# A change to a kernel

A Trainium2 kernel in raw Bass. Each change is traced through the code before it is run; then its result is given, and at the end why.

## The inputs

From the reference program:

~~~python
kernel_name = 'mk_decoder_preln_d1_seqx_r8_d7a0a1'
~~~

The reference program's inputs, by name, type and shape:

~~~text
x: float32 [8, 128, 512]
ctx_4096: float32 [8, 128, 512]
mask_BxSxS2_bk0: bool [8, 128, 128]
L0_attn_A_log: float32 [512, 16]
L0_attn_D: float32 [512]
L0_attn_x_proj_w: float32 [48, 512]
L0_attn_dt_proj_w: float32 [512, 16]
L0_attn_dt_proj_b: float32 [512]
L0_xattn_position_bias: float32 [32, 128, 128]
L0_xattn_ln_weight: float32 [512]
L0_xattn_w_q: float32 [4096, 512]
L0_xattn_w_k: float32 [4096, 512]
L0_xattn_w_v: float32 [4096, 512]
L0_xattn_w_out: float32 [512, 4096]
L0_ffn_W: float32 [512, 512]
L0_ffn_b: float32 [512]
L0_ffn_A: float32 [16, 16, 512]
L0_ffn_B: float32 [16, 512, 16]
L0_ffn_probs: float32 [16]
~~~

## The kernel

This version passes the check below. Parts that the changes do not touch are left out, as marked.

~~~python
from contextlib import ExitStack
import concourse.bass as bass
from concourse import mybir
F32 = mybir.dt.float32
F32R = mybir.dt.float32r
BF16 = mybir.dt.bfloat16
U8 = mybir.dt.uint8
ALU = mybir.AluOpType
ACT = mybir.ActivationFunctionType
AX_X = mybir.AxisListType.X
P = 128
B = 8
S = 128
D = 512
C = D // P
T = B * S
H = 32
N = 16
R = 16
RX = R + 2 * N
G = 4
NG = H // G
HB = B // 2
HT = HB * S
KP = 2 * G
STEPS = 2 * H
TRI = 3
NSTEP = N * C
E = 16
ER = E * 16 // P
WARM = 24
KY = 6
KZ = 10
SUMS = 2 * G + B
SPAN = 16
LEAD = 4
PER = 10
EPS = 1e-5
MASKED = -1e30
def decoder_layer(nc, a):
    k_dram = nc.dram_tensor("k_scratch", (STEPS, P, HT), F32, kind="Internal").ap()
    v_dram = nc.dram_tensor("v_scratch", (STEPS, P, HT), F32, kind="Internal").ap()
    xp_dram = nc.dram_tensor("xp_scratch", (2, N, T), F32, kind="Internal").ap()
    v_dram_g = v_dram.rearrange("(q h) p x -> q p h x", h=G)
    with ExitStack() as whole:
        def sb(stack, name, shape, dt=F32, side="left"):
            return stack.enter_context(nc.sbuf_tensor(name, shape, dt, side=side))
        acc = whole.enter_context(nc.psum_tensor("acc", [P, 4, 512], F32))
        misc = whole.enter_context(nc.psum_tensor("misc", [P, 4, 512], F32))
        psQ, psS, psT, psO = (misc[:, i, :] for i in range(4))
        b_ps = [bank.rearrange("p a t -> p (a t)") for bank in (acc[:, 2:4, :], misc[:, 0:2, :])]
        h_ps = misc[:, 2:4, :].rearrange("p a t -> p (a t)")
        base = sb(whole, "base", [P, B, D])
        ident = sb(whole, "ident", [P, P])
        maskadd = sb(whole, "maskadd", [P, B, S], BF16)
        anykey = sb(whole, "anykey", [P, B])
        lnw = sb(whole, "lnw", [P, C])
        stats = sb(whole, "stats", [P, B, 6])
        mv = sb(whole, "mv", [P, B, 2])
        var = sb(whole, "var", [P, 2 * B])
        rstd = sb(whole, "rstd", [P, 2 * B])
        tmp8 = sb(whole, "tmp8", [P, 2 * B])
        with ExitStack() as low:
            ctx_hi = sb(low, "ctx_hi", [P, C, T], F32R, "right")
            ctx_lo = sb(low, "ctx_lo", [P, C, T], F32R, "right")
            wraw = sb(low, "wraw", [P, C, G * P], F32, "right")
            wk_hi = sb(low, "wk_hi", [P, C, G * P], F32R, "right")
            wk_lo = sb(low, "wk_lo", [P, C, G * P], F32R, "right")
            wv_hi = sb(low, "wv_hi", [P, C, G * P], F32R, "right")
            wv_lo = sb(low, "wv_lo", [P, C, G * P], F32R, "right")
            kst = [sb(low, f"kst{i}", [P, HT], F32, "right") for i in range(2)]
            vst = [sb(low, f"vst{i}", [P, G, 2, P], F32, "right") for i in range(2)]
        with ExitStack() as tail:
            zf_hi = sb(tail, "zf_hi", [P, C, T], F32R, "right")
            zf_lo = sb(tail, "zf_lo", [P, C, T], F32R, "right")
            ffn_w = sb(tail, "ffn_w", [P, C, D], F32, "right")
            weff_hi = sb(tail, "weff_hi", [P, C, D], F32R, "right")
            weff_lo = sb(tail, "weff_lo", [P, C, D], F32R, "right")
            ea_sb = sb(tail, "ea_sb", [P, ER, D], F32, "right")
            eb_sb = sb(tail, "eb_sb", [P, ER, D], F32, "right")
            eprob = sb(tail, "eprob", [P, ER], F32, "right")
            ffn_b = sb(tail, "ffn_b", [P, D], F32, "right")
            xn = sb(tail, "xn", [P, B, D], F32, "right")
        with ExitStack() as scan:
            dt_ = sb(scan, "dt_", [P, C, T])
            u = sb(scan, "u", [P, C, T])
            bc = [sb(scan, f"bc{i}", [P, 2, T]) for i in range(TRI)]
            dA = [sb(scan, f"dA{i}", [P, B, S]) for i in range(2)]
            y = sb(scan, "y", [P, C, T])
            w = sb(scan, "w", [P, C, T])
            negA = sb(scan, "negA", [P, C, N])
            dskip = sb(scan, "dskip", [P, C])
            dtb = sb(scan, "dtb", [P, C])
            xpw = sb(scan, "xpw", [P, C, RX])
            dtw = sb(scan, "dtw", [R, D])
            maskraw = sb(scan, "maskraw", [P, B, S], U8)
        pair = range(2)
        z_hi = sb(whole, "z_hi", [P, C, T], F32R)
        z_lo = sb(whole, "z_lo", [P, C, T], F32R)
        wq_raw = [sb(whole, f"wq_raw{i}", [P, C, P]) for i in pair]
        wq_hi = [sb(whole, f"wq_hi{i}", [P, C, P], F32R) for i in pair]
        wq_lo = [sb(whole, f"wq_lo{i}", [P, C, P], F32R) for i in pair]
        wo_raw = [sb(whole, f"wo_raw{i}", [P, D]) for i in pair]
        wo_hi = [sb(whole, f"wo_hi{i}", [P, D], F32R) for i in pair]
        wo_lo = [sb(whole, f"wo_lo{i}", [P, D], F32R) for i in pair]
        k_sb = [sb(whole, f"k_sb{i}", [P, HT]) for i in pair]
        v_sb = [sb(whole, f"v_sb{i}", [P, HB, P]) for i in pair]
        q_sb = [sb(whole, f"q_sb{i}", [P, HT]) for i in pair]
        prob = [sb(whole, f"prob{i}", [P, HB, S]) for i in pair]
        pt_sb = [sb(whole, f"pt_sb{i}", [P, HB, S]) for i in pair]
        bias = [sb(whole, f"bias{i}", [P, S]) for i in pair]
        bm = [sb(whole, f"bm{i}", [P, HB, S]) for i in pair]
# ... lines 113 to 120 left out
        def sem(name):
            return whole.enter_context(nc.semaphore(name))
# ... lines 123 to 127 left out
        xp_stored = sem("xp_stored")
        bc_in = [sem(f"bc_in{i}") for i in range(TRI)]
        wq_in = [sem(f"wq_in{i}") for i in pair]
        wo_in = [sem(f"wo_in{i}") for i in pair]
# ... lines 132 to 142 left out
        sp_max, sp_abs, sp_exp = sem("sp_max"), sem("sp_abs"), sem("sp_exp")
        sp_log, sp_rest, sp_done, u_done = sem("sp_log"), sem("sp_rest"), sem("sp_done"), sem("u_done")
        a_exp, a_neg = sem("a_exp"), sem("a_neg")
        y_ready, da_free, da_ready = sem("y_ready"), sem("da_free"), sem("da_ready")
        y0_done, b_ready = sem("y0_done"), sem("b_ready")
        dbx_done, prod_done = sem("dbx_done"), sem("prod_done")
        yt_ps, x1_done, zn_done, zt_ps = sem("yt_ps"), sem("x1_done"), sem("zn_done"), sem("zt_ps")
        z_hi_done, z_lo_done = sem("z_hi_done"), sem("z_lo_done")
# ... lines 151 to 161 left out
        dve_chain = sem("dve_chain")
# ... lines 163 to 177 left out
        def known(g):
            return isinstance(g, int)
        def runs(g):
            return not known(g) or 0 <= g < STEPS
        def in_count(g, p, n):
            return n * (g // 2 + 1) if known(g) else n // 2 * (g - p) + n
        @block.sync
        def _(sp):
# ... lines 186 to 194 left out
            def k_store(g, j):
                sp.wait_ge(k_evac, KP * g + j + 1)
                sp.dma_start(k_dram[H * (j % 2) + G * g + j // 2], kst[j % 2][:]).then_inc(k_stored[j % 2], 16)
            def v_store(g, q):
                sp.wait_ge(v_evac, B * g + 2 * q + 2)
                sp.dma_start(v_dram_g[NG * (q // 2) + g, :, :, 2 * P * (q % 2):2 * P * (q % 2 + 1)],
                             vst[q % 2][:, :, :, :].rearrange("p h b d -> p h (b d)")).then_inc(v_stored[q % 2], 16)
            def load_w(w_of_group, c):
                sp.dma_start(wraw[:, c], w_of_group[:, c]).then_inc(wraw_in, 16)
            def k_group(g, more, start=3):
                for j in range(KP):
                    k_store(g, j)
                    if more and start <= j < start + C:
                        if j == start:
                            sp.wait_ge(w_lo_done, 2 * g + 1)
                        load_w(a["wk"][g + 1], j - start)
            def v_group(g, more):
                for q in range(4):
                    v_store(g, q)
                    if more and 1 <= q < 3:
                        if q == 1:
                            sp.wait_ge(w_lo_done, 2 * g + 2)
                        for c in range(2 * (q - 1), 2 * q):
                            load_w(a["wv"][g + 1], c)
# ... lines 219 to 229 left out
            def load_wq(h, p):
                sp.dma_start(wq_raw[p][:], a["wq"][h]).then_inc(wq_in[p], 16)
            def load_kb(g, h, p):
                sp.dma_start(k_sb[p][:], k_dram[g]).then_inc(kb_in[p], 16)
                sp.dma_start(bias[p][:], a["pbias"][h]).then_inc(kb_in[p], 16)
            for j in range(KY):
                k_store(NG - 1, j)
            sp.wait_ge(y_ready, NSTEP)
            for g in range(2):
                load_wq(g, g)
# ... lines 240 to 248 left out
            def head(g, half):
                return g % H if known(g) else g - H * half
# ... lines 251 to 289 left out
        def _(pe):
            def three(out, w_hi, w_lo, m_hi, m_lo, first, last):
                pe.matmul(out, w_hi, m_hi, start=first, stop=False)
                pe.matmul(out, w_hi, m_lo, start=False, stop=False)
                return pe.matmul(out, w_lo, m_hi, start=False, stop=last)
            def k_part(j, bank, c):
                hd, half = slice(j // 2 * P, (j // 2 + 1) * P), slice(j % 2 * HT, (j % 2 + 1) * HT)
                return three(acc[:, bank], wk_hi[:, c, hd], wk_lo[:, c, hd], ctx_hi[:, c, half], ctx_lo[:, c, half],
                             c == 0, c == C - 1)
            def k_sum(g, j):
                if j < 2:
                    pe.wait_ge(v_evac, B * g + j - 1)
                else:
                    pe.wait_ge(k_evac, KP * g + j - 1)
                for c in range(C):
                    mm = k_part(j, j % 2, c)
                mm.then_inc(k_done, 1)
            def v_sum(g, b):
                if b < 2:
                    pe.wait_ge(k_evac, KP * g + KP - 1 + b)
                else:
                    pe.wait_ge(v_evac, B * g + b - 1)
                tok = slice(b * S, (b + 1) * S)
                for c in range(C):
                    mm = three(acc[:, b % 2], ctx_hi[:, c, tok], ctx_lo[:, c, tok], wv_hi[:, c], wv_lo[:, c],
                               c == 0, c == C - 1)
                mm.then_inc(v_done, 1)
# ... lines 317 to 332 left out
            def k_sum_0(j):
                pe.wait_ge(k_evac, j - 3 if j < 6 else j - 1)
                for c in range(C):
                    mm = k_part(j, j % 2, c)
                mm.then_inc(k_done, 1)
            def dt_proj(c):
                if c >= 2:
                    pe.wait_ge(sp_abs, c - 1)
                for half in range(2):
                    mm = pe.matmul(misc[:, 2 * (c % 2) + half], dtw[:, c * P:(c + 1) * P],
                                   xp_sb[0:R, half * HT:(half + 1) * HT], start=True, stop=True)
                mm.then_inc(dt_ps, 1)
            def x_chunk(c):
                if c >= 2:
                    pe.wait_ge(xt_evac, c)
                for b in range(B):
                    if c == 0:
                        pe.wait_ge(ln1_done, b + 1)
                    mm = pe.transpose(misc[:, 2 * min(c, 1) + b // HB, b % HB * S:(b % HB + 1) * S],
                                      w_tok[:, b, c * P:(c + 1) * P], ident[:])
                mm.then_inc(xt_ps, 1)
            def x_proj(c):
                pe.wait_ge(xt_evac, c + 1)
                for half in range(2):
                    mm = pe.matmul(misc[0:RX, half], xpw[:, c], y[:, c, half * HT:(half + 1) * HT],
                                   start=(c == 0), stop=(c == C - 1))
                if c == C - 1:
                    mm.then_inc(xp_ps, 1)
# ... lines 361 to 383 left out
            def k_group(g, js):
                pe.wait_ge(w_lo_done, 2 * g)
                for j in js:
                    k_sum(g, j)
            def v_group(g, bs=range(B)):
                pe.wait_ge(w_lo_done, 2 * g + 1)
                for b in bs:
                    v_sum(g, b)
# ... lines 392 to 394 left out
            def last_sums(js):
                for j in js:
                    if j in (0, KP):
                        pe.wait_ge(w_lo_done, 2 * (NG - 1) + j // KP)
                    if j < KP:
                        k_sum(NG - 1, j)
                    else:
                        v_sum(NG - 1, j - KP)
            last_sums(range(KY))
            pe.wait_ge(y_ready, NSTEP)
            for b in range(B):
                if b >= 4:
# ... lines 407 to 422 left out
            def weff_sum_of(c):
                if c == 0:
                    pe.wait_ge(eb_done, ER)
                    pe.wait_ge(q_evac, STEPS)
                else:
                    pe.wait_ge(weff_sum, c)
                for e in range(ER):
                    mm = pe.matmul(psQ, ea_sb[:, e, c * P:(c + 1) * P], eb_sb[:, e], start=(e == 0), stop=(e == ER - 1))
                mm.then_inc(weff_ps, 1)
            def f_input(half, *free):
                bank = acc if half else misc
                for c in range(C):
                    pe.wait_ge(*free[c])
                    for b in range(HB):
                        if c == 0:
                            pe.wait_ge(ln3_done, half * HB + b + 1)
                        mm = pe.transpose(bank[:, c, b * S:(b + 1) * S], xn[:, half * HB + b, c * P:(c + 1) * P], ident[:])
                    mm.then_inc(zf_ps, 1)
            def step(g, par, half):
                p = par % 2
                if known(g) and STEPS <= g <= STEPS + 1:
                    weff_sum_of(2 * (g - STEPS))
                if known(g) and g == STEPS + 2:
                    f_input(0, (weff_sum, C), (sb_done, STEPS), (pt_evac, STEPS), (ot_lo_done, STEPS))
                if runs(g):
# ... lines 448 to 462 left out
                if runs(g - 1):
# ... lines 464 to 470 left out
                    mm.then_inc(s_done, 1)
                if known(g) and STEPS <= g <= STEPS + 1:
                    weff_sum_of(2 * (g - STEPS) + 1)
                if runs(g - 3):
                    h = (g - 3) % H if known(g) else 1
                    q = 1 - p
                    if known(g) and g == 3:
                        pe.wait_ge(k_evac, KP * NG)
                        pe.wait_ge(v_evac, B * NG)
                    pe.wait_ge(ot_lo_done, g - 2)
                    pe.wait_ge(wo_lo_done, g - 2)
                    for b in range(HB):
                        tok = slice(b * S, (b + 1) * S)
                        if known(g) and g - 3 == H:
                            pe.wait_ge(x2_done, b + 1)
                        mm = three(acc[:, b], ot_hi[q][:, tok], ot_lo[q][:, tok], wo_hi[q][:], wo_lo[q][:],
                                   h == 0, h == H - 1)
                    mm.then_inc(o_done, 1)
# ... lines 489 to 496 left out
            def behind(g):
                if g == 1:
                    last_sums(range(KZ + C, SUMS))
            pipeline(pe, step, behind)
            for half in range(2):
                if half:
                    f_input(1, *((x2_done, HB + c + 1) for c in range(C)))
                for b in range(half * HB, (half + 1) * HB):
# ... lines 505 to 507 left out
                    for c in range(C):
                        if b == half * HB:
                            if not half:
                                pe.wait_ge(weff_lo_done, c + 1)
                            pe.wait_ge(zf_lo_done, C * half + c + 1)
                        mm = three(misc[:, b % HB], zf_hi[:, c, tok], zf_lo[:, c, tok], weff_hi[:, c], weff_lo[:, c],
                                   c == 0, c == C - 1)
                    mm.then_inc(f_done, 1)
        @block.scalar
        def _(act):
            def inverse_root(n, part):
                act.wait_ge(ln_var, n)
                act.activation(tmp8[:, part], var[:, part], ACT.Ln).then_inc(ln_log, 1)
                act.wait_ge(ln_log, n)
                act.activation(rstd[:, part], tmp8[:, part], ACT.Exp, scale=-0.5).then_inc(ln_exp, 1)
            def split_w(m, hi):
                act.wait_ge(wraw_in, 16 * C * m)
                act.activation(hi[:], wraw[:], ACT.Copy).then_inc(w_hi_done, 1)
            def k_copy(g, j, first=False):
                act.wait_ge(k_done, KP * g + j + 1)
                if not first or j >= 2:
                    act.wait_ge(k_stored[j % 2], 16 * (KP // 2 * g + j // 2))
                bank = j if first and j < 4 else j % 2
                act.activation(kst[j % 2][:], acc[:, bank], ACT.Copy).then_inc(k_evac, 1)
            def v_copy(g, b, first=False):
                act.wait_ge(v_done, B * g + b + 1)
                q = b // 2
                if not first or q >= 2:
                    act.wait_ge(v_stored[q % 2], 16 * (2 * g + q // 2))
                act.activation(vst[q % 2][:, :, b % 2], acc[:, b % 2].rearrange("p (h d) -> p h d", d=P),
                               ACT.Copy).then_inc(v_evac, 1)
            def dA_exp(n, c):
                act.wait_ge(da_free, C * n + c + 1)
                act.activation(dA[c % 2][:, :, 1:S], dt_[:, c].rearrange("p (b s) -> p b s", s=S)[:, :, 1:S],
                               ACT.Exp, scale=negA[:, c, n:n + 1]).then_inc(da_ready, 1)
            def load_bc(n):
                if n >= TRI:
                    act.wait_ge(prod_done, C * (n - TRI + 1))
                    act.wait_ge(b_ready, n - TRI + 1)
                elif n == 2:
                    act.wait_ge(sp_done, C)
                act.dma_start(bc[n % TRI][:], xp_dram[:, n].partition_broadcast(P)).then_inc(bc_in[n % TRI], 16)
            def b_copy(n):
                act.wait_ge(bc_in[n % TRI], 16 * (n // TRI + 1))
                if n >= 2:
                    act.wait_ge(dbx_done, C * (n - 1))
                act.activation(b_ps[n % 2], bc[n % TRI][:, 0], ACT.Copy).then_inc(b_ready, 1)
            def exps(done, upto):
                for j in range(done, upto):
                    n, c = j // C, j % C
                    dA_exp(n, c)
                    if c == 2 and n + 2 < N:
                        load_bc(n + 2)
                    if c == 3 and n + 1 < N:
                        b_copy(n + 1)
                return max(done, upto)
            def due(s):
                return min(NSTEP, max(0, LEAD + PER * s // SPAN))
            for c in range(C):
                act.wait_ge(ctx_in[c], 32)
                act.activation(wk_hi[:, c], wraw[:, c], ACT.Copy).then_inc(wk_hi_0, 1)
                act.activation(ctx_hi[:, c], ctx_raw[:, c], ACT.Copy).then_inc(ctx_hi_done, 1)
            act.wait_ge(ident_done, 1)
            act.activation(anykey[:, 0:1], ident[:, 0:1], ACT.Ln, bias=1.0)
            for j in range(2):
                k_copy(0, j, True)
            inverse_root(1, slice(0, B))
            for j in range(2, 5):
                k_copy(0, j, True)
            split_w(1, wv_hi)
            k_copy(0, 5, True)
            def x_copy(c):
                act.wait_ge(xt_ps, c + 1)
                act.activation(y[:, c].rearrange("p (h t) -> p h t", t=HT), misc[:, 2 * min(c, 1):2 * min(c, 1) + 2],
                               ACT.Copy).then_inc(xt_evac, 1)
            x_copy(0)
            x_copy(1)
            k_copy(0, 6, True)
            x_copy(2)
            x_copy(3)
            act.wait_ge(params_in, 16 * 7)
            act.activation(negA[:], negA[:], ACT.Exp).then_inc(a_exp, 1)
            act.wait_ge(a_exp, 1)
            act.activation(negA[:], negA[:], ACT.Copy, scale=-1.0).then_inc(a_neg, 1)
            act.wait_ge(xp_ps, 1)
            act.activation(xp_sb[0:RX, :].rearrange("p (h t) -> p h t", t=HT), misc[0:RX, 0:2], ACT.Copy).then_inc(xp_evac, 1)
            act.wait_ge(xp_evac, 1)
            act.dma_start(xp_dram.rearrange("a n t -> (a n) t"), xp_sb[R:RX, :]).then_inc(xp_stored, 16)
# ... lines 596 to 598 left out
            def softplus_exp(c):
                act.wait_ge(sp_max, c + 1)
                act.activation(w[:, c].rearrange("p (h t) -> p h t", t=HT), misc[:, 2 * (c % 2):2 * (c % 2) + 2], ACT.Abs,
                               bias=dtb[:, c:c + 1]).then_inc(sp_abs, 1)
                act.wait_ge(sp_abs, c + 1)
                act.activation(w[:, c], w[:, c], ACT.Exp, scale=-1.0).then_inc(sp_exp, 1)
            def softplus_log(c):
                act.wait_ge(sp_exp, c + 1)
                act.activation(u[:, c], w[:, c], ACT.Ln, bias=1.0).then_inc(sp_log, 1)
            for n in range(2):
                act.wait_ge(xp_stored, 16)
                load_bc(n)
            softplus_exp(0)
            softplus_exp(1)
# ... lines 613 to 620 left out
            v_copy(0, 3, True)
            b_copy(0)
            act.wait_ge(a_neg, 1)
            emitted = exps(0, 2)
            for c in range(C):
                act.wait_ge(u_done, c + 1)
                act.activation(y[:, c], y[:, c], ACT.Copy, scale=dskip[:, c:c + 1]).then_inc(y0_done, 1)
            for b in range(4, B):
                emitted = exps(emitted, due(b - B))
                v_copy(0, b, True)
            for g in range(1, NG):
                for i in range(SUMS if g < NG - 1 else KZ - 2):
                    if i == 1:
                        act.wait_ge(v_done, B * g)
                        split_w(2 * g + 1, wv_hi)
                    if i == KP and g < NG - 1:
                        act.wait_ge(k_done, KP * g + KP)
                        split_w(2 * g + 2, wk_hi)
                    emitted = exps(emitted, due(SPAN * (g - 1) + i))
                    if i < KP:
                        k_copy(g, i)
                    else:
                        v_copy(g, i - KP)
            def last_copies(js):
                for j in js:
                    if j < KP:
                        k_copy(NG - 1, j)
                    else:
                        v_copy(NG - 1, j - KP)
            inverse_root(2, slice(0, 2 * B))
            last_copies(range(KZ - 2, KZ))
            def split_wq(g, p):
                act.wait_ge(wq_in[p], in_count(g, p, 16))
                if not known(g) or g > 1:
                    act.wait_ge(q_done, g - 1)
                act.activation(wq_hi[p][:], wq_raw[p][:], ACT.Copy).then_inc(wq_hi_done, 1)
            def split_wo(g, p):
                act.wait_ge(wo_in[p], in_count(g, p, 16))
                if not known(g) or g > 1:
                    act.wait_ge(o_done, g - 1)
                act.activation(wo_hi[p][:], wo_raw[p][:], ACT.Copy).then_inc(wo_hi_done, 1)
            def z_split(c):
                act.wait_ge(zt_ps, c + 1)
                act.activation(z_hi[:, c].rearrange("p (h t) -> p h t", t=HT), misc[:, 2 * (c % 2):2 * (c % 2) + 2], ACT.Copy,
                               scale=lnw[:, c:c + 1]).then_inc(z_hi_done, 1)
            for c in range(C):
# ... lines 667 to 669 left out
            def step(g, par, half):
                p = par % 2
                if runs(g):
                    act.wait_ge(q_done, g + 1)
                    if not known(g) or g > 1:
                        act.wait_ge(s_done, g - 1)
                    act.activation(q_sb[p][:], psQ, ACT.Copy).then_inc(q_evac, 1)
                if runs(g) and runs(g + 1):
                    split_wq(g + 1, 1 - p)
                if runs(g - 2):
                    split_wo(g - 2, p)
                if known(g) and g == STEPS + 1:
                    high_weff(range(2, 3))
                if runs(g - 1):
                    q = 1 - p
                    act.wait_ge(mx_done, g)
                    for b in range(HB):
                        last = act.activation(prob[q][:, b], prob[q][:, b], ACT.Exp, bias=negm[q][:, b:b + 1],
                                              accum_out=psum[q][:, b:b + 1])
                    last.then_inc(exp_done, 1)
                if runs(g - 2):
                    act.wait_ge(pv_done, g - 1)
                    if not known(g) or g > 3:
                        act.wait_ge(o_done, g - 3)
                    act.activation(ot_hi[p][:], psO, ACT.Copy).then_inc(ot_hi_done, 1)
                if known(g) and g == STEPS - 2:
                    inverse_root(3, slice(0, HB))
                if known(g) and g == STEPS:
                    high_weff(range(2))
            def high_weff(cs):
                for c in cs:
                    act.wait_ge(weff_sum, c + 1)
                    act.activation(weff_hi[:, c], ffn_w[:, c], ACT.Copy).then_inc(weff_hi_done, 1)
            def behind(g):
                if g == 1:
                    last_copies(range(KZ + C, SUMS))
            pipeline(act, step, behind)
            high_weff(range(3, C))
            for half in range(2):
                bank = acc if half else misc
                for c in range(C):
                    act.wait_ge(zf_ps, C * half + c + 1)
                    act.activation(zf_hi[:, c, half * HT:(half + 1) * HT], bank[:, c], ACT.Copy).then_inc(zf_hi_done, 1)
                if half == 0:
                    inverse_root(4, slice(HB, B))
        @block.vector
        def _(dve):
            links = [0]
            def link(ins):
                links[0] += 1
                ins.then_inc(dve_chain, 1)
                dve.wait_ge(dve_chain, links[0])
            def moments(tile, bs):
                for b in bs:
                    last = dve.bn_stats(stats[:, b], tile[:, b])
                link(last)
                for b in bs:
                    last = dve.bn_aggr(mv[:, b], stats[:, b])
                link(last)
            def refine(n, part):
                dve.wait_ge(ln_exp, n)
                link(dve.tensor_tensor(tmp8[:, part], rstd[:, part], rstd[:, part], ALU.mult))
                link(dve.tensor_tensor(tmp8[:, part], tmp8[:, part], var[:, part], ALU.mult))
                link(dve.tensor_scalar(tmp8[:, part], tmp8[:, part], -0.5, 1.5, ALU.mult, ALU.add))
                link(dve.tensor_tensor(rstd[:, part], rstd[:, part], tmp8[:, part], ALU.mult))
            def norm(out, tile, b):
                return dve.tensor_scalar(out, tile, mv[:, b, 0:1], rstd[:, b:b + 1], ALU.subtract, ALU.mult)
            for c in range(C):
                dve.wait_ge(ctx_hi_done, c + 1)
                dve.tensor_tensor(ctx_lo[:, c], ctx_raw[:, c], ctx_hi[:, c].bitcast(F32), ALU.subtract).then_inc(ctx_lo_done, 1)
            everyone = slice(0, B)
            for i in range(2):
                dve.wait_ge(x_in[i], 16)
                moments(w_tok, range(HB * i, HB * (i + 1)))
            dve.tensor_scalar(var[:, 0:B], mv[:, :, 1], EPS, None, ALU.add).then_inc(ln_var, 1)
            refine(1, everyone)
            for b in range(B):
                norm(w_tok[:, b], w_tok[:, b], b).then_inc(ln1_done, 1)
            dve.wait_ge(params_in, 16 * 7)
            dve.tensor_scalar(maskadd[:], maskraw[:], 1.0, -MASKED, ALU.subtract, ALU.mult).then_inc(mask_done, 1)
            dve.tensor_reduce(anykey[:], maskraw[:], AX_X, ALU.max).then_inc(mask_done, 1)
            def softplus_max(c):
                dve.wait_ge(dt_ps, c + 1)
                dve.tensor_scalar(dt_[:, c].rearrange("p (h t) -> p h t", t=HT), misc[:, 2 * (c % 2):2 * (c % 2) + 2],
                                  dtb[:, c:c + 1], 0.0, ALU.add, ALU.max).then_inc(sp_max, 1)
            def rest_of_one(c):
                e, v = w[:, c], v_tile[c]
                dve.wait_ge(sp_exp, c + 1)
                link(dve.tensor_scalar(v, e, 1.0, -1.0, ALU.add, ALU.add))
                dve.tensor_tensor(v, e, v, ALU.subtract).then_inc(sp_rest, 1)
            def softplus_sum(c):
                v = v_tile[c]
                dve.wait_ge(sp_rest, c + 1)
                dve.wait_ge(sp_log, c + 1)
                link(dve.tensor_tensor(v, v, u[:, c], ALU.add))
                dve.tensor_tensor(dt_[:, c], dt_[:, c], v, ALU.add).then_inc(sp_done, 1)
            v_tile = [dA[c][:, :, :].rearrange("p b s -> p (b s)") for c in range(2)] + [bc[2][:, c] for c in range(2)]
            softplus_max(0)
            softplus_max(1)
            rest_of_one(0)
            softplus_max(2)
            rest_of_one(1)
            softplus_max(3)
            rest_of_one(2)
            rest_of_one(3)
            for c in range(C):
                softplus_sum(c)
                if c < 2:
                    dve.wait_ge(sp_done, c + 1)
                    dve.memset(dA[c][:, :, 0:1], 0.0).then_inc(da_free, 1)
            for c in range(C):
                dve.wait_ge(sp_done, c + 1)
                dve.tensor_tensor(u[:, c], dt_[:, c], y[:, c], ALU.mult).then_inc(u_done, 1)
            def dbx(n, c):
                j = C * n + c
                if c == 0:
                    dve.wait_ge(b_ready, n + 1)
                if n == 0:
                    dve.wait_ge(u_done, c + 1)
                if j:
                    dve.wait_ge(prod_done, j)
                dve.tensor_tensor(h_ps, u[:, c], b_ps[n % 2], ALU.mult).then_inc(dbx_done, 1)
            def scan_step(n, c):
                j = C * n + c
                dve.wait_ge(da_ready, j + 1)
                dve.wait_ge(dbx_done, j + 1)
                dve.tensor_tensor_scan(h_ps, dA[c % 2][:, :, :].rearrange("p b s -> p (b s)"), h_ps, 0.0,
                                       ALU.mult, ALU.add).then_inc(da_free, 1)
            def times_c(n, c):
                j = C * n + c
                if c == 0:
                    dve.wait_ge(bc_in[n % TRI], 16 * (n // TRI + 1))
                if n:
                    dve.wait_ge(y_ready, j - C + 1)
                dve.wait_ge(da_free, j + 3)
                dve.tensor_tensor(w[:, c], h_ps, bc[n % TRI][:, 1], ALU.mult).then_inc(prod_done, 1)
            for n in range(N):
                for c in range(C):
                    dbx(n, c)
                    scan_step(n, c)
                    times_c(n, c)
            dve.wait_ge(x_again, 16)
            for b in range(B):
                dve.wait_ge(yt_ps, b + 1)
                dve.tensor_tensor(base[:, b], base[:, b], misc[:, b % 4], ALU.add).then_inc(x1_done, 1)
                if b:
                    dve.wait_ge(x1_done, b)
                    dve.bn_stats(stats[:, b - 1], base[:, b - 1])
            dve.wait_ge(x1_done, B)
            link(dve.bn_stats(stats[:, B - 1], base[:, B - 1]))
            for b in range(B):
                last = dve.bn_aggr(mv[:, b], stats[:, b])
            link(last)
            dve.tensor_scalar(var[:, 0:B], mv[:, :, 1], EPS, None, ALU.add)
            dve.tensor_scalar(var[:, B:2 * B], mv[:, :, 1], 1.0 + EPS, EPS * EPS, ALU.mult, ALU.add).then_inc(ln_var, 1)
            refine(2, slice(0, 2 * B))
            for b in range(B):
                dve.tensor_scalar(w_tok[:, b], base[:, b], mv[:, b, 0:1], rstd[:, B + b:B + b + 1], ALU.subtract,
                                  ALU.mult).then_inc(zn_done, 1)
            link(dve.tensor_tensor(tmp8[:, 0:B], mv[:, :, 0], rstd[:, 0:B], ALU.mult))
            link(dve.tensor_scalar(tmp8[:, B:2 * B], rstd[:, 0:B], 1.0, None, ALU.add))
            for b in range(B):
                last = dve.tensor_scalar(base[:, b], base[:, b], tmp8[:, B + b:B + b + 1], tmp8[:, b:b + 1], ALU.mult,
                                         ALU.subtract)
            link(last)
            for c in range(C):
                dve.wait_ge(z_hi_done, c + 1)
                dve.scalar_tensor_tensor(z_lo[:, c].rearrange("p (h t) -> p h t", t=HT), misc[:, 2 * (c % 2):2 * (c % 2) + 2],
                                         lnw[:, c:c + 1], z_hi[:, c].bitcast(F32).rearrange("p (h t) -> p h t", t=HT),
                                         ALU.mult, ALU.subtract).then_inc(z_lo_done, 1)
            def step(g, par, half):
                p = par % 2
                if runs(g - 2):
# ... lines 843 to 845 left out
                    dve.wait_ge(rec_done, g - 1)
                    dve.tensor_tensor(rec[p][:], rec[p][:], anykey[:, sh * HB:(sh + 1) * HB], ALU.mult).then_inc(recv_done, 1)
                    dve.wait_ge(recv_done, g - 1)
                    dve.tensor_tensor(prob[p][:], prob[p][:], rec[p][:, :].unsqueeze(2).to_broadcast([P, HB, S]),
                                      ALU.mult).then_inc(p_ready, 1)
                    if known(g) and g >= STEPS:
                        sum_weff(2 * (g - STEPS))
                    dve.wait_ge(t_done, g - 1)
# ... lines 854 to 856 left out
                if runs(g - 1):
# ... lines 858 to 860 left out
                    if not known(g) or g > 2:
                        dve.wait_ge(t_done, g - 2)
                    dve.tensor_tensor(prob[q][:], psS.rearrange("p (b k) -> p b k", k=S), bm[q][:], ALU.add).then_inc(sb_done, 1)
                    dve.wait_ge(sb_done, g)
                    dve.tensor_reduce(negm[q][:], prob[q][:], AX_X, ALU.max, negate=True).then_inc(mx_done, 1)
                if known(g):
                    if g - 3 == H - 1:
# ... lines 868 to 881 left out
            def add_sums(half):
                dve.wait_ge(o_done, (half + 1) * H)
                for b in range(HB):
                    dve.tensor_tensor(base[:, half * HB + b], base[:, half * HB + b], acc[:, b], ALU.add).then_inc(x2_done, 1)
            def sum_weff(c):
                dve.wait_ge(weff_ps, c + 1)
                dve.tensor_tensor(ffn_w[:, c], ffn_w[:, c], psQ, ALU.add).then_inc(weff_sum, 1)
            def low_weff(cs):
                for c in cs:
                    dve.wait_ge(weff_hi_done, c + 1)
                    dve.tensor_tensor(weff_lo[:, c], ffn_w[:, c], weff_hi[:, c].bitcast(F32), ALU.subtract).then_inc(weff_lo_done, 1)
            def moments_3(half):
                part = slice(half * HB, (half + 1) * HB)
                dve.wait_ge(x2_done, (half + 1) * HB)
                moments(base, range(half * HB, (half + 1) * HB))
                dve.tensor_scalar(var[:, part], mv[:, part, 1], EPS, None, ALU.add).then_inc(ln_var, 1)
            def norm_3(bs):
                if bs[0] % HB == 0:
                    refine(3 + bs[0] // HB, slice(bs[0], bs[0] + HB))
                for b in bs:
                    norm(xn[:, b], base[:, b], b).then_inc(ln3_done, 1)
            def f_split(half):
                bank = acc if half else misc
                for c in range(C):
                    dve.wait_ge(zf_hi_done, C * half + c + 1)
                    dve.tensor_tensor(zf_lo[:, c, half * HT:(half + 1) * HT], bank[:, c],
                                      zf_hi[:, c, half * HT:(half + 1) * HT].bitcast(F32), ALU.subtract).then_inc(zf_lo_done, 1)
            def finish(bs):
                for b in bs:
                    dve.wait_ge(bias_added, b + 1)
                    dve.wait_ge(f_done, b + 1)
                    dve.tensor_tensor(base[:, b], base[:, b], misc[:, b % HB], ALU.add).then_inc(out_ready, 1)
            pipeline(dve, step)
            low_weff(range(2, C))
            f_split(0)
            add_sums(1)
            moments_3(1)
            norm_3(range(HB, B))
            finish(range(2))
            f_split(1)
            finish(range(2, B))
        @block.gpsimd
        def _(pool):
            pool.memset(ident[:], 0.0).then_inc(ident_set, 1)
            pool.wait_ge(ident_set, 1)
            pool.affine_select(out=ident[:], in_=ident[:], compare_op=ALU.not_equal, fill=1.0, base=0,
                               pattern=[[-1, P]], channel_multiplier=1).then_inc(ident_done, 1)
            for c in range(C):
                pool.wait_ge(wk_hi_0, c + 1)
                pool.tensor_tensor(wk_lo[:, c], wraw[:, c], wk_hi[:, c].bitcast(F32), ALU.subtract).then_inc(wk_lo_0, 1)
            def low_w(m, hi, lo):
                pool.wait_ge(w_hi_done, m)
                pool.tensor_tensor(lo[:], wraw[:], hi[:].bitcast(F32), ALU.subtract).then_inc(w_lo_done, 1)
            def add_y(j):
                c = j % C
                if j < C:
                    pool.wait_ge(y0_done, c + 1)
                pool.wait_ge(prod_done, j + 1)
                pool.tensor_tensor(y[:, c], y[:, c], w[:, c], ALU.add).then_inc(y_ready, 1)
            low_w(1, wv_hi, wv_lo)
            low_w(2, wk_hi, wk_lo)
            added = 0
            for m in range(3, 2 * NG):
                for j in range(added, LEAD + PER * (m - 3) // 2):
                    add_y(j)
                added = LEAD + PER * (m - 3) // 2
                low_w(m, wv_hi if m % 2 else wk_hi, wv_lo if m % 2 else wk_lo)
            for j in range(added, NSTEP):
                add_y(j)
            def low_wq(g, p):
                pool.wait_ge(wq_hi_done, g + 1)
                pool.tensor_tensor(wq_lo[p][:], wq_raw[p][:], wq_hi[p][:].bitcast(F32), ALU.subtract).then_inc(wq_lo_done, 1)
            low_wq(0, 0)
            def step(g, par, half):
                p = par % 2
                if runs(g) and runs(g + 1):
                    low_wq(g + 1, 1 - p)
                if runs(g):
                    sh = g // H if known(g) else half
                    if known(g) and g == 0:
                        pool.wait_ge(mask_done, 1)
                    pool.wait_ge(kb_in[p], in_count(g, p, 32))
                    if not known(g) or g >= 2:
                        pool.wait_ge(sb_done, g - 1)
                    pool.tensor_tensor(bm[p][:], bias[p][:, :].unsqueeze(1).to_broadcast([P, HB, S]),
                                       maskadd[:, sh * HB:(sh + 1) * HB], ALU.add).then_inc(bm_done, 1)
                if runs(g - 2):
                    pool.wait_ge(wo_hi_done, g - 1)
                    pool.tensor_tensor(wo_lo[p][:], wo_raw[p][:], wo_hi[p][:].bitcast(F32), ALU.subtract).then_inc(wo_lo_done, 1)
            def step_and_tail(g, par, half):
                step(g, par, half)
                if known(g) and g == H:
                    pool.wait_ge(ffn_in, 16 * 6)
                    for e in range(ER):
                        pool.tensor_scalar(eb_sb[:, e], eb_sb[:, e], eprob[:, e:e + 1], 1.0, ALU.mult, ALU.mult).then_inc(eb_done, 1)
                if known(g) and STEPS <= g <= STEPS + 1:
                    add_bias(0, range(2 * (g - STEPS), 2 * (g - STEPS) + 2))
            def add_bias(half, bs):
                pool.wait_ge(ln3_done, (half + 1) * HB)
                for b in bs:
                    b += half * HB
                    pool.tensor_tensor(base[:, b], base[:, b], ffn_b[:], ALU.add).then_inc(bias_added, 1)
            pipeline(pool, step_and_tail)
            add_bias(1, range(HB))
def kernel(**inputs):
# ... lines 987 to 990 left out
    def chunks(m):
        m = np.asarray(m)
        return m.reshape(m.shape[0] // P, P, -1).transpose(1, 0, 2)
    def groups(m, heads):
        m = np.asarray(m)
        return m.reshape(H // heads, heads * P, C, P).transpose(0, 3, 2, 1)
    arrays = {
        "x": x,
# ... lines 999 to 1019 left out
    for name, v in arrays.items():
        v = np.ascontiguousarray(v)
        given[f"in_{name}"] = v
        a[name] = nc.dram_tensor(f"in_{name}", v.shape, mybir.dt.from_np(v.dtype), kind="ExternalInput").ap()
    a["out"] = nc.dram_tensor("out_x", x.shape, F32, kind="ExternalOutput").ap()
    decoder_layer(nc, a)
    r = run(nc, [given], core_ids=[0])
    return r.results[0]["out_x"]
~~~

## The check

Each version is built for the chip and then run in the instruction-level simulator with its race detector on. The run must end, and the outputs must be finite and agree with the reference within bounds. A version can fail by a data race, a semaphore race, a deadlock, NaN or inf, wrong values, a read of memory that it has not written, or a refusal by the build. The simulator fills memory that was never written with NaN and refuses most reads of bytes that still belong to an earlier tile. The race detector takes semaphore waits and drains, with what follows from them, as order. Queue order serves between TensorE's matmuls and transposes, except in the row-tile case below; on another engine it does not order a compute instruction's write after an earlier compute instruction's read, whatever the distance. It also counts as data races, when nothing orders them, two engines on one PSUM bank and 32-partition quadrant, reads included; two matmuls from different row tiles of one tiling mode into one bank and quadrant; and two Pool instructions in which different Q7 cores both read or both write the same 16 partitions, the cores being counted from each operand's start partition. A wait on an engine's compute instruction covers its earlier compute instructions. Most reads of SBUF or PSUM bytes last written under another tensor's name are refused, padding included.

## Change 1, to the kernel above

~~~diff
--- before.py
+++ after.py
@@ -25,7 +25,8 @@
 KP = 2 * G
 STEPS = 2 * H
 TRI = 3
-NSTEP = N * C
+PAIRS = C // 2
+NSTEP = N * PAIRS
 E = 16
 ER = E * 16 // P
 WARM = 24
@@ -35,6 +36,7 @@
 SPAN = 16
 LEAD = 4
 PER = 10
+ADDED = 2
 EPS = 1e-5
 MASKED = -1e30
 def decoder_layer(nc, a):
@@ -48,8 +50,8 @@
         acc = whole.enter_context(nc.psum_tensor("acc", [P, 4, 512], F32))
         misc = whole.enter_context(nc.psum_tensor("misc", [P, 4, 512], F32))
         psQ, psS, psT, psO = (misc[:, i, :] for i in range(4))
-        b_ps = [bank.rearrange("p a t -> p (a t)") for bank in (acc[:, 2:4, :], misc[:, 0:2, :])]
-        h_ps = misc[:, 2:4, :].rearrange("p a t -> p (a t)")
+        b_ps = acc[:, 2:4, :].rearrange("p a t -> p (a t)")
+        h_ps = misc[:, :, :].rearrange("p a t -> p (a t)")
         base = sb(whole, "base", [P, B, D])
         ident = sb(whole, "ident", [P, P])
         maskadd = sb(whole, "maskadd", [P, B, S], BF16)
@@ -85,7 +87,7 @@
             dt_ = sb(scan, "dt_", [P, C, T])
             u = sb(scan, "u", [P, C, T])
             bc = [sb(scan, f"bc{i}", [P, 2, T]) for i in range(TRI)]
-            dA = [sb(scan, f"dA{i}", [P, B, S]) for i in range(2)]
+            dA = [sb(scan, f"dA{i}", [P, 2, B, S]) for i in range(2)]
             y = sb(scan, "y", [P, C, T])
             w = sb(scan, "w", [P, C, T])
             negA = sb(scan, "negA", [P, C, N])
@@ -536,33 +538,36 @@
                     act.wait_ge(v_stored[q % 2], 16 * (2 * g + q // 2))
                 act.activation(vst[q % 2][:, :, b % 2], acc[:, b % 2].rearrange("p (h d) -> p h d", d=P),
                                ACT.Copy).then_inc(v_evac, 1)
-            def dA_exp(n, c):
-                act.wait_ge(da_free, C * n + c + 1)
-                act.activation(dA[c % 2][:, :, 1:S], dt_[:, c].rearrange("p (b s) -> p b s", s=S)[:, :, 1:S],
+            def dA_exp(k, i):
+                n, c = k // PAIRS, k % PAIRS * 2 + i
+                if k < PAIRS:
+                    act.wait_ge(sp_done, c + 1)
+                act.wait_ge(da_free, k + 1)
+                act.activation(dA[k % 2][:, i, :, 1:S], dt_[:, c].rearrange("p (b s) -> p b s", s=S)[:, :, 1:S],
                                ACT.Exp, scale=negA[:, c, n:n + 1]).then_inc(da_ready, 1)
             def load_bc(n):
                 if n >= TRI:
-                    act.wait_ge(prod_done, C * (n - TRI + 1))
+                    act.wait_ge(prod_done, PAIRS * (n - TRI + 1))
                     act.wait_ge(b_ready, n - TRI + 1)
                 elif n == 2:
                     act.wait_ge(sp_done, C)
                 act.dma_start(bc[n % TRI][:], xp_dram[:, n].partition_broadcast(P)).then_inc(bc_in[n % TRI], 16)
             def b_copy(n):
                 act.wait_ge(bc_in[n % TRI], 16 * (n // TRI + 1))
-                if n >= 2:
-                    act.wait_ge(dbx_done, C * (n - 1))
-                act.activation(b_ps[n % 2], bc[n % TRI][:, 0], ACT.Copy).then_inc(b_ready, 1)
+                if n >= 1:
+                    act.wait_ge(dbx_done, PAIRS * n)
+                act.activation(b_ps, bc[n % TRI][:, 0], ACT.Copy).then_inc(b_ready, 1)
             def exps(done, upto):
-                for j in range(done, upto):
-                    n, c = j // C, j % C
-                    dA_exp(n, c)
-                    if c == 2 and n + 2 < N:
-                        load_bc(n + 2)
-                    if c == 3 and n + 1 < N:
-                        b_copy(n + 1)
+                for e in range(done, upto):
+                    k, n = e // 2, e // (2 * PAIRS)
+                    dA_exp(k, e % 2)
+                    if n and e % (2 * PAIRS) == 1:
+                        b_copy(n)
+                        if n + 1 < N:
+                            load_bc(n + 1)
                 return max(done, upto)
             def due(s):
-                return min(NSTEP, max(0, LEAD + PER * s // SPAN))
+                return min(2 * NSTEP, max(0, LEAD + PER * s // SPAN))
             for c in range(C):
                 act.wait_ge(ctx_in[c], 32)
                 act.activation(wk_hi[:, c], wraw[:, c], ACT.Copy).then_inc(wk_hi_0, 1)
@@ -763,7 +768,7 @@
                 dve.wait_ge(sp_log, c + 1)
                 link(dve.tensor_tensor(v, v, u[:, c], ALU.add))
                 dve.tensor_tensor(dt_[:, c], dt_[:, c], v, ALU.add).then_inc(sp_done, 1)
-            v_tile = [dA[c][:, :, :].rearrange("p b s -> p (b s)") for c in range(2)] + [bc[2][:, c] for c in range(2)]
+            v_tile = [dA[c][:, 0].rearrange("p b s -> p (b s)") for c in range(2)] + [bc[2][:, c] for c in range(2)]
             softplus_max(0)
             softplus_max(1)
             rest_of_one(0)
@@ -776,38 +781,42 @@
                 softplus_sum(c)
                 if c < 2:
                     dve.wait_ge(sp_done, c + 1)
-                    dve.memset(dA[c][:, :, 0:1], 0.0).then_inc(da_free, 1)
+                    for i in range(2):
+                        last = dve.memset(dA[c][:, i, :, 0:1], 0.0)
+                    last.then_inc(da_free, 1)
             for c in range(C):
                 dve.wait_ge(sp_done, c + 1)
                 dve.tensor_tensor(u[:, c], dt_[:, c], y[:, c], ALU.mult).then_inc(u_done, 1)
-            def dbx(n, c):
-                j = C * n + c
-                if c == 0:
+            def two(t):
+                return t.unsqueeze(1).to_broadcast([P, 2, T])
+            def dbx(k):
+                n, q = k // PAIRS, k % PAIRS
+                if q == 0:
                     dve.wait_ge(b_ready, n + 1)
                 if n == 0:
-                    dve.wait_ge(u_done, c + 1)
-                if j:
-                    dve.wait_ge(prod_done, j)
-                dve.tensor_tensor(h_ps, u[:, c], b_ps[n % 2], ALU.mult).then_inc(dbx_done, 1)
-            def scan_step(n, c):
-                j = C * n + c
-                dve.wait_ge(da_ready, j + 1)
-                dve.wait_ge(dbx_done, j + 1)
-                dve.tensor_tensor_scan(h_ps, dA[c % 2][:, :, :].rearrange("p b s -> p (b s)"), h_ps, 0.0,
+                    dve.wait_ge(u_done, 2 * q + 2)
+                if k:
+                    dve.wait_ge(prod_done, k)
+                dve.tensor_tensor(h_ps.rearrange("p (c t) -> p c t", t=T), u[:, 2 * q:2 * q + 2], two(b_ps),
+                                  ALU.mult).then_inc(dbx_done, 1)
+            def scan_step(k):
+                dve.wait_ge(da_ready, 2 * k + 2)
+                dve.wait_ge(dbx_done, k + 1)
+                dve.tensor_tensor_scan(h_ps, dA[k % 2][:, :, :, :].rearrange("p c b s -> p (c b s)"), h_ps, 0.0,
                                        ALU.mult, ALU.add).then_inc(da_free, 1)
-            def times_c(n, c):
-                j = C * n + c
-                if c == 0:
+            def times_c(k):
+                n, q = k // PAIRS, k % PAIRS
+                if q == 0:
                     dve.wait_ge(bc_in[n % TRI], 16 * (n // TRI + 1))
                 if n:
-                    dve.wait_ge(y_ready, j - C + 1)
-                dve.wait_ge(da_free, j + 3)
-                dve.tensor_tensor(w[:, c], h_ps, bc[n % TRI][:, 1], ALU.mult).then_inc(prod_done, 1)
-            for n in range(N):
-                for c in range(C):
-                    dbx(n, c)
-                    scan_step(n, c)
-                    times_c(n, c)
+                    dve.wait_ge(y_ready, k - PAIRS + 1)
+                dve.wait_ge(da_free, k + 3)
+                dve.tensor_tensor(w[:, 2 * q:2 * q + 2], h_ps.rearrange("p (c t) -> p c t", t=T),
+                                  two(bc[n % TRI][:, 1]), ALU.mult).then_inc(prod_done, 1)
+            for k in range(NSTEP):
+                dbx(k)
+                scan_step(k)
+                times_c(k)
             dve.wait_ge(x_again, 16)
             for b in range(B):
                 dve.wait_ge(yt_ps, b + 1)
@@ -932,22 +941,23 @@
             def low_w(m, hi, lo):
                 pool.wait_ge(w_hi_done, m)
                 pool.tensor_tensor(lo[:], wraw[:], hi[:].bitcast(F32), ALU.subtract).then_inc(w_lo_done, 1)
-            def add_y(j):
-                c = j % C
-                if j < C:
-                    pool.wait_ge(y0_done, c + 1)
-                pool.wait_ge(prod_done, j + 1)
-                pool.tensor_tensor(y[:, c], y[:, c], w[:, c], ALU.add).then_inc(y_ready, 1)
+            def add_y(k):
+                q = k % PAIRS
+                if k < PAIRS:
+                    pool.wait_ge(y0_done, 2 * q + 2)
+                pool.wait_ge(prod_done, k + 1)
+                pool.tensor_tensor(y[:, 2 * q:2 * q + 2], y[:, 2 * q:2 * q + 2], w[:, 2 * q:2 * q + 2],
+                                   ALU.add).then_inc(y_ready, 1)
             low_w(1, wv_hi, wv_lo)
             low_w(2, wk_hi, wk_lo)
             added = 0
             for m in range(3, 2 * NG):
-                for j in range(added, LEAD + PER * (m - 3) // 2):
-                    add_y(j)
-                added = LEAD + PER * (m - 3) // 2
+                for k in range(added, ADDED + PER * (m - 3) // 4):
+                    add_y(k)
+                added = ADDED + PER * (m - 3) // 4
                 low_w(m, wv_hi if m % 2 else wk_hi, wv_lo if m % 2 else wk_lo)
-            for j in range(added, NSTEP):
-                add_y(j)
+            for k in range(added, NSTEP):
+                add_y(k)
             def low_wq(g, p):
                 pool.wait_ge(wq_hi_done, g + 1)
                 pool.tensor_tensor(wq_lo[p][:], wq_raw[p][:], wq_hi[p][:].bitcast(F32), ALU.subtract).then_inc(wq_lo_done, 1)
~~~

### Trace

**Step 1, the hunks.**
- Constants: PAIRS=2, so NSTEP goes from 64 to 32. ADDED=2.
- PSUM: `b_ps` becomes one buffer, acc banks 2-3. `h_ps` takes misc banks 0-3.
- `dA[i]` becomes [P,2,B,S], 8 KiB each (plus 8 KiB in all).
- ACT: `dA_exp`, `load_bc`, `b_copy`, `exps` and `due` are recounted over da_free, da_ready, sp_done, prod_done, dbx_done, b_ready and bc_in.
- DVE: `v_tile` uses half 0 of dA, and there are two memsets per da_free. `dbx`, `scan_step` and `times_c` work on pairs of chunks.
- Pool: `add_y` works on pairs, with a new schedule.

**Step 2, shapes and operands.** `h_ps` is 2048 fp32 per partition, four banks. `dbx` multiplies u[:, 2q:2q+2], [P,2,1024] in SBUF, by `two(b_ps)`, a step-0 view in PSUM: one PSUM input. The scan reads dA from SBUF and h_ps from PSUM; `times_c` reads h_ps and bc. The Trainium skill's PSUM page allows VectorE one PSUM tensor input, and each instruction has one. All outputs are 4-byte. The one-bank limit is for a matmul output, not for these. Operands start at partition 0. Legal.

**Step 3, does the scan leak between chunks?** The flat order is (c b s), and column 0 of each of the 16 runs must be 0. `for i in range(2): last = dve.memset(dA[c][:, i, :, 0:1], 0.0)` covers both halves. Exps write only 1:S of both halves. All 2048 elements are written under dA's name. The v_tile data in half 0 is overwritten in 1:S by the exps and at 0 by the memset, after `dve.wait_ge(sp_done, c + 1)`. Closed.

**Step 4, da_free and da_ready.** The two memset groups give 2, and scan k gives k+3. `dA_exp(k)` waits k+1: k=0 needs memset group 0, k=1 group 1, k=2 value 3 = scan 0, the earlier reader of dA[0]; k=31 needs 32 = scan 29. Each k makes two da_ready increments, and the scan waits 2k+2. `times_c` waits k+3, which is its own scan. Is dt_[:,1] ready for k=0, i=1? `act.wait_ge(sp_done, c + 1)` gives 2. For k=1 it gives 3 and 4. Closed.

**Step 5, h_ps over misc 0-1.** The last earlier users are dt_proj (PE), softplus_max (DVE) and softplus_exp (ACT). Before dbx(0), DVE passed sp_exp 4, after ACT's last Abs reads, and dt_ps 4, after PE's writes. Its own reads come before u_done 2, which dbx(0) waits. At the end, y transposes into misc follow `pe.wait_ge(y_ready, NSTEP)`: 32 adds, each after prod_done. Between steps, dbx(k) waits prod_done k. Within a step, the scan waits dbx_done k+1. No unordered pair on printed lines. PE lines 361-383 are left out.

**Step 6, the single b_ps.** b_copy(n) waits dbx_done 2n, so dbx(2n-1), the last reader of B(n-1), is done. dbx(2n) waits b_ready n+1. k and v sums of later groups use acc banks 0-1. Does it deadlock? b_copy(n) stands after exps 4n and 4n+1, which need scan 2n-2 only. dbx(2n-1) needs prod_done 2n-1, hence scan 2n-2, whose exps end at 4n-3. Scan 2n-1 needs exps to 4n-1, emitted earlier. No cycle. First: n=1 at e=5; last: n=15 at e=61.

**Step 7, bc ring.** load_bc(0) and (1) are issued up front, load_bc(2) at e=5 after sp_done 4, when v_tile's use of bc[2] is over. load_bc(3) at e=9 waits prod_done 2: steps 0,1 read bc[0] and are finished; b_ready 1 covers b_copy(0). load_bc(15) at e=57 waits prod_done 26 = all of n=12. bc_in counts 16*(n//3+1) hold: successive loads of one slot are separated by waits on products that needed the former load. Closed.

**Step 8, y and w.** times_c(k) for k≥2 waits y_ready k-1, so add_y(k-2), which read the same pair of w, is done. add_y(k) waits prod_done k+1 and thereby follows add_y(k-2) on y. add_y(0) waits y0_done 2 and add_y(1) waits 4. For k<2, w's earlier readers are covered by sp_rest and sp_log. Closed.

**Step 9, the schedule as a cycle.** Before low_w(m) Pool makes 2+10(m-3)//4 adds. m=3: 2 adds, 4 exps; m=4: 4 adds, 8 exps; m=5: 7 adds, 14 exps; m=14: 29 adds, 58 exps; m=15: 32 adds, 64 exps. ACT in g=1 has emitted 8 by i=7 and 9 at i=8 before the first v_copy that needs low_w(3). low_w(4) is needed by k_copy(2,0), after due(16)=14. The wraw load for split_w(4) needs low_w(3), hence 4 exps, already out. In g=7, due(96)=64 is out at i=0. In reverse, an exp or b_copy of step k needs at most k-3 adds: at e=7, k=3; at e=13, k=6, with 7 adds allowed. Early calls due(-4..-1) give 1,2,2,3. No deadlock.

**Step 10, space.** Left permanent: about 19456 bytes. Scan: 106496 + 256+16+16+768+2048+1024 = 110624, top about 130080. The low stack on the right: 32768+8192+32768+4096+8192 = 86016. The sum is about 216096; the Trainium skill gives about 208 KiB = 212992. Before it was about 207904. The allocator does not refuse, because `low` is closed before `scan` opens; but about 3.1 KiB may overlap.

**Step 11, what overlaps?** The lowest right buffer is vst[1], at 126976. The left top is maskraw, dtw and the last bytes of xpw. vst[1] is first written by v_copy(0,2). maskraw's readers precede softplus_max on DVE, xpw's precede xp_ps, and dtw's are the four dt_proj, before dt_ps 4. ACT passes sp_max 4 in softplus_exp(3). Whether v_copy(0,2) stands behind that is in lines 613-620, left out; v_copy(0,3), the other half, is followed by no softplus work. These parameters are dead once softplus has begun, and vst is fully rewritten before its store, so the overlap looks harmless but not proven.

**Step 12, the shift of y and w.** y moves to 93184-109568, w to 109568-125952. The attention buffers on the left: q_sb and prob now lie on dA, bias and bm still on y, most of the rest on y instead of w. k_sb and v_sb stay on dA, dead at y_ready 32. bias was already on y, so its load keeps needing the order it had (lines 240-248 left out); now y's region also takes ot buffers, written only after z and attention, past y's transposes. The right tail ends near 128990, above w. No new early writer is found.

**Step 13, weighing.** Counts, banks and operands close. The riskiest new access is dbx(0) writing misc 0-1, closed by `dve.wait_ge(sp_exp, c + 1)` at c=3 and `dve.wait_ge(u_done, 2 * q + 2)`. The remaining risk is the narrow overlap of vst[1] with dtw and maskraw, whose deciding lines are unseen. The forecast is a pass.

Verdict before the run: it passes the check (chance of passing: 77 in 100).

### Result

The version passed the check. It also gave the right result on a Trainium2 chip.

## Why change 1 passed

A near version failed with a data race:

~~~text
RaceCondition: Single-core race (core 0)
WRITE(dt_) without proper synchronization with prior op READ(dt_) which is Activation instruction #50, but this WRITE is only synchronized with Activation instructions through #44.
Prior Instruction I-2501 : ACT Activation wait:S[da_free]>=1 out=[dt.float32@dA0_set+1025:[[2048, 128], [128, 8], [1, 127]]] in=[dt.float32@dt__set+1025:[[4096, 128], [128, 8], [1, 127]], 0, dt.float32@negA_set+16:[[64, 128], [1, 1]], 0] func=ActivationFunctionType.Exp  update:S[da_ready]++1
[cut]
~~~

From that version to this one:

~~~diff
--- before.py
+++ after.py
@@ -541,4 +541,6 @@
             def dA_exp(k, i):
                 n, c = k // PAIRS, k % PAIRS * 2 + i
+                if k < PAIRS:
+                    act.wait_ge(sp_done, c + 1)
                 act.wait_ge(da_free, k + 1)
                 act.activation(dA[k % 2][:, i, :, 1:S], dt_[:, c].rearrange("p (b s) -> p b s", s=S)[:, :, 1:S],
~~~

The easiest place to break is the first read of `dt_` by the exps. One `da_free` step now releases exps for two chunks, but the memset that raises it follows the softplus of only one. `da_free` 1 comes after `softplus_sum(0)`, while exp k=0, i=1 reads `dt_[:, 1]`, which `softplus_sum(1)` has yet to rewrite. At k=1, `da_free` 2 comes before `softplus_sum(2)` and `softplus_sum(3)`.

`if k < PAIRS: act.wait_ge(sp_done, c + 1)` closes all of these. From k=2 on, `da_free` 3 needs scan 0, and DVE reaches that scan only after `u_done` 2 and all four softplus sums.

The near version lacks those two lines. Its message names the ACT Exp with `wait:S[da_free]>=1`, input `dt__set+1025` and scale `negA_set+16`: chunk 1, n=0. The unordered WRITE(dt_) is not identified by instruction; it is likely the last `tensor_tensor` of `softplus_sum(1)`. Its waits reach only Activation #44, and the read is #50.

In the old kernel each chunk had its own exp count: chunk 1 waited `da_free` 2, after `sp_done` 2, and chunk 2 waited for scan 0. The deciding rule is the checker's ordering by semaphore waits; the counts come from the code.

The trace in hindsight. The forecast was right. Step 4 decided it: it asked whether `dt_[:,1]` is ready for k=0, i=1, and quoted the `sp_done` wait that the near version lacks. Step 13 nevertheless named the `dbx(0)` write to misc 0-1 as riskiest.

One false number, in step 10: "about 3.1 KiB may overlap". The step's own totals give 216096 - 212992 = 3104 bytes, about 3.0 KiB. The counts of steps 4 and 6 to 9 recompute correctly.

Step 11 says the overlapped parameters "are dead once softplus has begun". That is false for `dtw`: `dt_proj(2)` and `dt_proj(3)` read it after `pe.wait_ge(sp_abs, c - 1)`, that is after the first softplus Abs. It is dead only at `dt_ps` 4, as the same step says earlier. In step 12, "bm still on y" is not exact: by the sizes printed, the last 1 KiB of `bm[1]` lay on the old `w`.

Step 11 rests on left-out lines for the place of `v_copy(0,2)`, and step 12 on unseen buffers and on the bias load's order; step 5 leaves PE lines open. The simulator pass settles these doubts for the checker only. The chip run gave the right result but proves no ordering.

To carry over. When a per-chunk semaphore is regrouped so that one count releases work on two chunks, check for the first trips that the count still implies the second chunk's data is final. If it does not, look for a separate wait on that chunk's producer.
